# A change to a kernel

A Trainium2 kernel in raw Bass. Each change is traced through the code before it is run; then its result is given, and at the end why.

## The inputs

From the reference program:

~~~python
kernel_name = 'mk_adj_preln_d4_adj_r2_318d94'
~~~

The reference program's inputs, by name, type and shape:

~~~text
x: float32 [2048, 128]
adj: float32 [2048, 2048]
L1_gnn_W: float32 [128, 256]
L1_gnn_b: float32 [128]
L2_gnn_conv_w: float32 [7, 128, 128]
L2_gnn_conv_b: float32 [7, 128]
L2_gnn_pool_w: float32 [3, 128]
L2_gnn_bn_g: float32 [7, 128]
L2_gnn_bn_b: float32 [7, 128]
L3_gnn_weight: float32 [256, 128]
~~~

## The kernel

This version passes the check below. Parts that the changes do not touch are left out, as marked.

~~~python
import concourse.bass as bass
from concourse import mybir
from contextlib import ExitStack
F32 = mybir.dt.float32
F16 = mybir.dt.float16
BF16 = mybir.dt.bfloat16
I32 = mybir.dt.int32
U32 = mybir.dt.uint32
ALU = mybir.AluOpType
ACT = mybir.ActivationFunctionType
AX = mybir.AxisListType
P = 128
N0 = 2048
NL = [N0 >> l for l in range(4)]
TL = [n // P for n in NL]
QL = [max(1, n // 512) for n in NL]
CW = [min(512, n) for n in NL]
# ... lines 18 to 22 left out
GL = [0, 1, 2, 3, 2, 1, 0]
RANKS_BEFORE = {3: 2, 4: 1, 5: 0}
class Banks:
# ... lines 26 to 28 left out
        self.at = {}
        self.turn = {"aux": 0}
    def plan(self, stage, n, banks=None):
        for i in range(n):
            b = banks[i % len(banks)] if banks else 4 + self.turn["aux"] % 4
            if not banks:
                self.turn["aux"] += 1
            self.at[(stage, i)] = (b, self.count[b])
            self.count[b] += 1
    def bank(self, stage, i=0):
        return self.at[(stage, i)][0]
    def wait_free(self, pe, stage, i=0):
        b, nth = self.at[(stage, i)]
        if nth:
            pe.wait_ge(self.free[b], nth)
    def filled(self, ins, stage, i=0):
        ins.then_inc(self.full[self.at[(stage, i)][0]], 1)
    def wait_full(self, eng, stage, i=0):
        b, nth = self.at[(stage, i)]
        eng.wait_ge(self.full[b], nth + 1)
    def read(self, ins, stage, i=0):
        ins.then_inc(self.free[self.at[(stage, i)][0]], 1)
    def wait_read(self, eng, stage, i=0):
        b, nth = self.at[(stage, i)]
        eng.wait_ge(self.free[b], nth + 1)
class Steps:
    def __init__(self, eng, sem):
        self.eng, self.sem, self.n = eng, sem, 0
    def did(self, ins):
        ins.then_inc(self.sem, 1)
        self.n += 1
    def settle(self):
        self.eng.wait_ge(self.sem, self.n)
def graph_stack_kernel(nc, x, adj, sage_w, sage_b, conv_w, conv_b, pool_w, bn_g, bn_b, cat_w, out, debug=None):
    ctx = ExitStack()
    with ctx:
        def sb(name, shape, dt=F32):
            return ctx.enter_context(nc.sbuf_tensor(name, shape, dt))
        sems = {}
        def sem(name):
            if name not in sems:
                sems[name] = ctx.enter_context(nc.semaphore(name))
            return sems[name]
# ... lines 72 to 76 left out
        big = sb("big", [P, 32768])
        mid = sb("mid", [P, 14336])
        def view(base, kb, shape, dt=F32):
            size = 1
            for n in shape:
                size *= n
            words = size * (4 if dt in (F32, I32, U32) else 2) // 4
            a = base[:, int(kb * 256):int(kb * 256) + words]
            if dt != F32:
                a = a.bitcast(dt)
            if len(shape) == 2:
                a = a.rearrange("p (a b) -> p a b", a=shape[0])
            return a
# ... lines 90 to 97 left out
        aT = {1: view(mid, 0, [8, NL[1]]), 2: view(mid, 40, [4, NL[2]]), 3: view(mid, 48, [2, NL[3]])}
# ... lines 99 to 122 left out
        dn_row = {0: view(mid, 40, [N0]), 1: view(mid, 32, [NL[1]]), 2: view(mid, 52, [NL[2]]),
                  3: view(big, 127, [NL[3]])}
        sel_l = [view(big, 32 * j, [16, 1024], F16) for j in range(2)]
        sel_b = [[view(big, 64 + 8 * s + 4 * j, [16, P], F16) for j in range(2)] for s in range(3)]
        g_ring = [view(big, 88 + 8 * s, [N0]) for s in range(3)]
        b_ring = [[view(big, 112 + 8 * s + 4 * j, [N0], F16) for j in range(2)] for s in range(2)]
        gst = [view(big, 96 + 4 * s, [1024]) for s in range(2)]
        bst = [view(big, 104 + 4 * s, [1024]) for s in range(2)]
        nst = [view(big, 88 + 4 * s, [1024]) for s in range(2)]
        zTs = view(big, 112, [1024])
        ys = view(big, 116, [8, P])
        xin = view(big, 120, [1024])
# ... lines 135 to 140 stand in the diff
        xs_s = view(big, 116, [4, P])
        rank_row = {0: view(mid, 50, [N0], F16), 1: view(mid, 48, [NL[1]], F16), 2: view(big, 114, [NL[2]], F16)}
        rank_diag = view(mid, 55, [4, P], F16)
        up_hot = {0: [view(mid, 40 + 4 * s, [N0], F16) for s in range(2)],
                  1: [view(big, 116 + 2 * s, [NL[1]], F16) for s in range(2)],
                  2: [view(big, 116 + 2 * s, [NL[2]], F16) for s in range(2)]}
        feat2 = view(big, 124, [NL[2]])
        feat3 = view(big, 126, [NL[3]])
        def lsel(l):
            return view(big, 64, [TL[l], NL[l + 1]]), view(big, 80, [TL[l], NL[l + 1]])
        ident = sb("ident", [P, P])
        ident16 = sb("ident16", [P, P], F16)
        plus_s = sb("plus_s", [P, P], F16)
        minus_s = sb("minus_s", [P, P], F16)
        ones = sb("ones", [P, P])
# ... lines 156 to 161 stand in the diff
        cols = sb("cols", [P, 24])
        rnorm = sb("rnorm", [P, 6])
        stats = sb("stats", [P, 16, 6])
# ... lines 165 to 175 stand in the diff
        vals = sb("vals", [P, 16])
        rank = [sb(f"rank{l}", [P, TL[l]]) for l in range(3)]
        perm = [sb(f"perm{l}", [P, TL[l] // 2], I32) for l in range(3)]
        permf = sb("permf", [P, 8])
# ... lines 180 to 185 stand in the diff
        bk.plan("msg", 4, accs)
        bk.plan("adjT", 64)
        bk.plan("csum", 1)
# ... lines 189 to 191 left out
        bk.plan("dnrow0", 4)
        bk.plan("out1", 4)
        bk.plan("hT2", 4)
# ... lines 195 to 208 stand in the diff
        for rt in range(4):
            bk.plan(f"selL0_{rt}", 4)
        bk.plan("selB0_0", 4)
        for c in range(8):
# ... lines 213 to 218 left out
            else:
                if c < 7:
                    bk.plan(f"selB0_{c + 1}", 4)
                for half in range(2):
                    bk.plan(f"sel0_{c}_{half}", 1, [2 * (c % 2) + half])
# ... lines 224 to 232 stand in the diff
                for rt in range(TL[l + 1]):
                    bk.plan(f"selL{l}_{rt}", QL[l])
                    bk.plan(f"selB{l}_{rt}", QL[l])
                for c in range(TL[l + 1]):
                    bk.plan(f"sel{l}_{c}", 1, [c % 4])
# ... lines 238 to 248 left out
        levels, down, up, convs = range(4), (1, 2), (2, 1, 0), range(7)
        signals = {
            "ln_mv": [(s, 16) for s in range(4)], "ln_std": [(s, 4) for s in range(4)],
            "ln_r": [(s, 4) for s in range(4)], "ln_h": [(s, 16) for s in range(4)],
            "x_hi": [(s, 4) for s in (1, 3)], "x_lo": [(s, 4) for s in (1, 3)],
            "y_hi": [(g, 16) for g in (0, 6)], "z": [(g, QL[GL[g]]) for g in convs],
            "bn_mv": [(g, 1) for g in convs], "bn_std": [(g, 1) for g in convs],
# ... lines 256 to 267 stand in the diff
            "up_hot_used": [(l, TL[l + 1] - 1) for l in up],
        }
        for r in range(2):
            signals[f"a_out_{r}"] = [(l, 8 * TL[l]) for l in down]
            signals[f"gs_in_{r}"] = signals[f"bs_in_{r}"] = [(l, 8 * TL[l + 1]) for l in down]
        def at(name, stage, n):
            before = 0
            for s, total in signals[name]:
                if s == stage:
                    return sem(name), before + n
                before += total
            raise KeyError((name, stage))
        def aux(stage, i=0):
            return ps[:, bk.bank(stage, i), :]
# ... lines 282 to 287 left out
        def scratch(l):
            if l == 0:
                return srow0, cmp0, pay0, xs0
            return srow_s, cmp_s, pay_s, xs_s
        def blk(t):
            return slice((t % 4) * P, (t % 4 + 1) * P)
        def chunk_tiles(l, q):
            return range(4 * q, min(4 * q + 4, TL[l]))
        def ring_row_in(eng, it):
            eng.wait_ge(sem(f"row_in{it % 4}"), 16 * (it // 4 + 1))
        def sel_read(eng, l, c):
            if l == 1:
                bk.wait_read(eng, f"sel0_{c}_0")
                bk.wait_read(eng, f"sel0_{c}_1")
# ... lines 302 to 308 stand in the diff
            sp.dma_start(x_nat[:, :, :], x.rearrange("(t p) d -> p t d", p=P)).then_inc(sem("x_in"), 16)
            sp.dma_start(vec_rows[0:7, :], conv_b).then_inc(sem("vec_in"), 16)
            sp.dma_start(vec_rows[7:14, :], bn_g).then_inc(sem("vec_in"), 16)
            sp.dma_start(vec_rows[14:21, :], bn_b).then_inc(sem("vec_in"), 16)
            sp.dma_start(vec_rows[21:24, :], pool_w).then_inc(sem("vec_in"), 16)
            sp.dma_start(sagew, sage_w).then_inc(sem("vec_in"), 16)
            for it in range(16):
                if it >= 4:
                    sp.wait_ge(sem("row_used_pe"), it - 3)
                    if it % 2:
                        sp.wait_ge(sem("rows_dve"), (it - 4) // 2 + 1)
                    else:
                        sp.wait_ge(sem("rows_act"), (it - 4) // 2 + 1)
                    sp.wait_ge(sem("colacc"), it - 3)
                sp.dma_start(ring[it % 4], adj[it * P:(it + 1) * P, :]).then_inc(sem(f"row_in{it % 4}"), 16)
                if it == 3:
                    sp.dma_start(cw[:, :, :], conv_w.rearrange("g c o -> c g o")).then_inc(sem("w_in"), 16)
                    sp.dma_start(sageb, sage_b.partition_broadcast(P)).then_inc(sem("bias_in"), 16)
            sp.wait_ge(sem("at_hi"), 64)
            bk.wait_read(sp, "adjT", 60)
            bk.wait_read(sp, "adjT", 61)
            bk.wait_read(sp, "adjT", 62)
            bk.wait_read(sp, "adjT", 63)
            for j in range(2):
                for jt in range(0, 16, 4):
                    sp.dma_start(atp_dram[j][jt * P:(jt + 4) * P, :].rearrange("(t p) k -> p t k", p=P),
                                 atp[j][:, jt:jt + 4, :]).then_inc(sem("at_out"), 16)
            def pay_out(l):
                for q in range(QL[l]):
                    bk.wait_read(sp, f"pay{l}", q)
                sp.dma_start(pay_dram[l].rearrange("(t p) d -> p t d", p=P), scratch(l)[2][:, 0:TL[l], :])\
                    .then_inc(sem("pay_out"), 16)
            def rows_out(l):
                for c in range(TL[l]):
                    sp.wait_ge(*at("unit", l, c + 1))
                    sel_read(sp, l, c)
# ... lines 345 to 351 stand in the diff
                sp.dma_start(at_lo[:, jt:jt + 4, :],
                             atp_dram[1][jt * P:(jt + 4) * P, :].rearrange("(t p) k -> p t k", p=P))\
                    .then_inc(sem("at_lo_back"), 16)
            pay_out(0)
            rows_out(1)
            for half in range(2):
                bk.wait_full(sp, f"sel0_7_{half}")
            for jt in range(0, 16, 4):
                sp.dma_start(at_hi[:, jt:jt + 4, :],
                             atp_dram[0][jt * P:(jt + 4) * P, :].rearrange("(t p) k -> p t k", p=P))\
                    .then_inc(sem("at_hi_back"), 16)
            pay_out(1)
            rows_out(2)
# ... lines 365 to 371 stand in the diff
            at_lo_in(12)
            for q in range(4):
                bk.wait_full(sp, "dnrow0b", q)
            sp.dma_start(catw, cat_w.rearrange("(a c) o -> c a o", a=2)).then_inc(sem("catw_in"), 16)
            for q in range(4):
                bk.wait_read(sp, "out3", q)
                sp.dma_start(out[q * 512:(q + 1) * 512, :].rearrange("(t p) d -> p t d", p=P),
                             x_nat[:, 4 * q:4 * q + 4, :]).then_inc(sem("out"), 16)
            sp.wait_ge(sem("out"), 64)
        @block.gpsimd
        def _(pool):
            for tile in (ident[:, :], ident16[:, :], plus_s[:, :], minus_s[:, :], below):
                nc.gpsimd.memset(tile, 0.0).then_inc(sem("cleared"), 1)
            nc.gpsimd.memset(ones[:, :], 1.0).then_inc(sem("ones"), 1)
            nc.gpsimd.memset(ones_bf[:, :], 1.0).then_inc(sem("ones"), 1)
            nc.gpsimd.memset(ones16[:, :], 1.0).then_inc(sem("ones"), 1)
            pool.wait_ge(sem("cleared"), 5)
            for tile, fill, op in ((ident[:, :], 1.0, ALU.not_equal), (ident16[:, :], 1.0, ALU.not_equal),
                                   (plus_s[:, :], S, ALU.not_equal), (minus_s[:, :], -S, ALU.not_equal),
                                   (below, 1.0, ALU.is_ge)):
                nc.gpsimd.affine_select(out=tile, in_=tile, compare_op=op, fill=fill,
# ... lines 393 to 398 stand in the diff
            pool.wait_ge(sem("consts"), 5)
            for it in range(16):
                ring_row_in(pool, it)
# ... lines 402 to 404 left out
                nc.gpsimd.tensor_tensor(dblk[:, it % 2, :], a[:, it * P:(it + 1) * P], ident[:, :], ALU.add)\
                    .then_inc(sem("dblk"), 1)
                if it:
                    pool.wait_ge(sem("colacc"), it)
                    nc.gpsimd.tensor_tensor(colacc, colacc, a, ALU.add).then_inc(sem("colacc"), 1)
# ... lines 410 to 415 left out
            def gather_features(l):
                pool.wait_ge(*at("pay_out", l, 16))
                for t in range(TL[l + 1]):
                    gather(scratch(l)[3][:, t, :], pay_dram[l], perm[l][:, t:t + 1].bitcast(U32), sem("xs_in"))
            def unit_diag(l, c):
                sel_read(pool, l, c)
                b = aT[l][:, c, c * P:(c + 1) * P]
                nc.gpsimd.affine_select(out=b, in_=b, compare_op=ALU.not_equal, fill=1.0,
                                        base=0, pattern=[[-1, P]], channel_multiplier=1)\
                    .then_inc(sem("unit"), 1)
            pool.wait_ge(*at("bn", 0, 4))
            nc.gpsimd.iota(iota16, pattern=[[1, N0]], base=0, channel_multiplier=0,
                           allow_small_or_imprecise_dtypes=True).then_inc(sem("iota"), 1)
# ... lines 429 to 453 left out
            for l in (1, 2):
                for c in range(TL[l]):
                    sel_read(pool, l, c)
                nc.gpsimd.iota(iota_s, pattern=[[1, 512]], base=0, channel_multiplier=0,
                               allow_small_or_imprecise_dtypes=True).then_inc(sem("iota"), 1)
                bk.wait_read(pool, f"perm{l}")
                pool.wait_ge(*at("aT_out", l, 16 * TL[l]))
                for r in range(2):
                    pool.wait_ge(*at(f"a_out_{r}", l, 16 * TL[l] // 2))
                for rt in range(TL[l + 1]):
                    if rt >= 2:
                        for q in range(QL[l]):
                            bk.wait_full(pool, f"selL{l}_{rt - 2}", q)
                            bk.wait_full(pool, f"selB{l}_{rt - 2}", q)
                    pl = perm[l][:, rt:rt + 1].bitcast(U32)
                    gather(gst[rt % 2][:, 0:NL[l]], a_dram[l], pl, sem(f"gs_in_{rt % 2}"))
                    gather(bst[rt % 2][:, 0:NL[l]], at_dram[l], pl, sem(f"bs_in_{rt % 2}"))
# ... lines 471 to 474 left out
        def _(act):
            def copy_out(stage, i, dst, src, **kw):
                bk.wait_full(act, stage, i)
                bk.read(nc.scalar.activation(dst, src, ACT.Copy, **kw), stage, i)
            def layernorm(s, split):
# ... lines 480 to 484 left out
                def rest(c):
# ... lines 486 to 490 left out
                    if split:
                        act.wait_ge(*at("ln_h", s, 4 * c + 4))
                        nc.scalar.activation(xh[:, 4 * c:4 * c + 4, :], h_nat[:, 4 * c:4 * c + 4, :],
                                             ACT.Copy, scale=S).then_inc(sem("x_hi"), 1)
# ... lines 495 to 500 left out
            nc.scalar.activation(sagewT, aux("setup")[:, 0:256], ACT.Copy).then_inc(sem("sagewT"), 1)
# ... lines 502 to 506 left out
            for it in range(16):
                for q in range(4):
                    bk.wait_full(act, "adjT", 4 * it + q)
                    nc.scalar.activation(at_hi[:, 4 * q:4 * q + 4, it * P:(it + 1) * P],
                                         aux("adjT", 4 * it + q).rearrange("p (a b) -> p a b", a=4),
                                         ACT.Copy, scale=S).then_inc(sem("at_hi"), 1)
# ... lines 513 to 521 left out
            for q in range(4):
                copy_out("msg", q, zT0[:, q * 512:(q + 1) * 512], ps[:, q, :])
            def hT_out(stage):
                for q in range(4):
                    copy_out(stage, q, hT[:, q * 512:(q + 1) * 512], aux(stage, q))
            def product_out(stage):
                for q in range(4):
                    copy_out(stage, q, zT0[:, q * 512:(q + 1) * 512], ps[:, q, :], scale=1.0 / (S * S))
            def degree_root(l):
                act.wait_ge(*at("deg", l, 2))
                nc.scalar.activation(degs[:, 1, 0:TL[l]], degs[:, 0, 0:TL[l]], ACT.Sqrt)\
                    .then_inc(sem("deg_root"), 1)
            def dn_row_out(l, stage):
# ... lines 535 to 542 stand in the diff
                for q in range(QL[l]):
                    bk.wait_full(act, f"y{g}", q)
                    ts = chunk_tiles(l, q)
                    for t in ts:
                        src = aux(f"y{g}", q)[:, blk(t)]
                        if l == 0:
                            nc.scalar.activation(xh[:, t, :], src, ACT.Copy, scale=dny[:, t:t + 1])\
                                .then_inc(sem("y_hi"), 1)
                        else:
# ... lines 552 to 557 stand in the diff
                        copy_out(f"rankrow{up}", q, rank_row[up][:, q * CW[up]:(q + 1) * CW[up]],
                                 aux(f"rankrow{up}", q)[:, 0:CW[up]])
                for q in range(QL[l]):
                    bk.wait_read(act, f"conv{g}", q)
# ... lines 562 to 568 left out
                for q in range(QL[l]):
                    sl = slice(q * w, (q + 1) * w)
                    nc.scalar.activation(bn_out(g)[:, sl], z_of(g)[:, sl], ACT.Identity,
                                         bias=bnp[:, 5:6], scale=bnp[:, 4:5]).then_inc(sem("bn"), 1)
            def pooling(l):
                bk.wait_read(act, f"scol{l}")
                nc.scalar.activation(vals[:, 0:TL[l]], scol[:, 0:TL[l]], ACT.Tanh).then_inc(sem("vals"), 1)
                act.wait_ge(*at("vals", l, 1))
                pay = scratch(l)[2]
                for q in range(QL[l]):
                    bk.wait_full(act, f"pay{l}", q)
                    ts = chunk_tiles(l, q)
                    for t in ts:
                        ins = nc.scalar.activation(pay[:, t, 0:P], aux(f"pay{l}", q)[:, blk(t)],
# ... lines 583 to 603 stand in the diff
            dn_row_out(0, "dnrow0")
            product_out("prod1")
            layernorm(2, False)
            hT_out("hT2")
            conv(0)
            pooling(0)
            def sel_l0(rt):
                for q in range(4):
                    bk.wait_full(act, f"selL0_{rt}", q)
                    nc.scalar.activation(sel_l[0][:, 4 * q:4 * q + 4, rt * P:(rt + 1) * P],
                                         aux(f"selL0_{rt}", q).rearrange("p (a b) -> p a b", a=4), ACT.Copy, scale=S)\
                        .then_inc(sem("sel_hi"), 1)
            def sel_b0(c):
                if c >= 3:
                    for half in range(2):
                        bk.wait_full(act, f"sel0_{c - 3}_{half}")
# ... lines 620 to 641 left out
            def up_natural(l):
                for q in range(QL[l + 1]):
                    n = len(chunk_tiles(l + 1, q))
                    bk.wait_full(act, f"upnat{l}", q)
                    nc.scalar.activation(up_parts[0][:, 4 * q:4 * q + n, :].rearrange("p a b -> p (a b)"),
# ... lines 647 to 655 stand in the diff
                    for rt in range(TL[l + 1]):
                        for q in range(QL[l]):
                            n = len(chunk_tiles(l, q))
                            copy_out(f"selL{l}_{rt}", q, lsel(l)[0][:, 4 * q:4 * q + n, rt * P:(rt + 1) * P],
                                     aux(f"selL{l}_{rt}", q)[:, 0:n * P].rearrange("p (a b) -> p a b", a=n))
                    for c in range(TL[l + 1]):
                        copy_out(f"sel{l}_{c}", 0, aT[l + 1][:, c, :], ps[:, c % 4, 0:NL[l + 1]])
                    kept_features(l)
            for g, l in ((3, 2), (4, 1), (5, 0)):
                up_natural(l)
                if l == 0:
                    dn_row_out(0, "dnrow0b")
# ... lines 668 to 672 left out
        def _(dve):
            own = Steps(dve, sem("dve_own"))
# ... lines 675 to 710 left out
            V.tensor_tensor(degs[:, 0, 0:3], cols[:, 21:24], cols[:, 21:24], ALU.mult).then_inc(sem("pool_sq"), 1)
# ... lines 712 to 735 left out
            def add_message(q):
                bk.wait_full(dve, "msg_nat", q)
                for t in range(4 * q, 4 * q + 4):
                    ins = V.scalar_tensor_tensor(x_nat[:, t, :], aux("msg_nat", q)[:, blk(t)], csum[:, 0, t:t + 1],
                                                 x_nat[:, t, :], ALU.mult, ALU.add)
                bk.read(ins, "msg_nat", q)
                bk.wait_read(dve, "msg_nat", q)
            layernorm(1, add_message, True)
            def degrees(l):
                n = TL[l]
                if l == 0:
                    dve.wait_ge(sem("rows_act"), 8)
# ... lines 748 to 761 stand in the diff
                V.tensor_scalar(degs[:, 0, 0:n], degs[:, 0, 0:n], 1e-30, None, ALU.max).then_inc(sem("deg"), 1)
                dve.wait_ge(*at("deg_root", l, 1))
                own.did(V.reciprocal(degs[:, 1, 0:n], degs[:, 1, 0:n]))
                own.settle()
                V.tensor_tensor(dn[l][:, :], degs[:, 1, 0:n], degs[:, 2, 0:n], ALU.mult).then_inc(sem("dn"), 1)
# ... lines 767 to 789 left out
            def conv(g, stage_dn):
                l, w = GL[g], CW[GL[g]]
                if l == 0:
                    for q in range(4):
                        dve.wait_ge(*at("y_hi", g, 4 * q + 4))
                        dve.wait_ge(sem("dny"), 1)
                        for t in chunk_tiles(0, q):
                            ins = V.scalar_tensor_tensor(xl[:, t, :], aux(f"y{g}", q)[:, blk(t)], dny[:, t:t + 1],
# ... lines 798 to 807 left out
                def scaled(q):
                    bk.wait_read(dve, stage_dn, q)
                    bk.wait_full(dve, f"conv{g}", q)
                    sl = slice(q * w, (q + 1) * w)
# ... lines 812 to 831 left out
            def pooling(l):
                n, w = NL[l], CW[l]
                srow, cmp = scratch(l)[0:2]
                V.tensor_scalar(pool_b, ones[:, :], cols[:, 21 + l:22 + l], None, ALU.mult).then_inc(sem("pool_b"), 1)
                for q in range(QL[l]):
                    bk.wait_full(dve, f"score{l}", q)
                    bk.read(V.tensor_scalar(srow[:, q * w:(q + 1) * w], ps[:, q, 0:w], rnorm[:, l:l + 1], CLAMP,
                                            ALU.mult, ALU.min), f"score{l}", q)
                for q in range(QL[l]):
                    bk.wait_read(dve, f"score{l}", q)
                V.tensor_scalar(srow[:, 0:n], srow[:, 0:n], -CLAMP, None, ALU.max).then_inc(sem("srow"), 1)
# ... lines 843 to 858 stand in the diff
                    own.settle()
# ... lines 860 to 867 stand in the diff
                k = NL[l + 1]
                for t in range(TL[l]):
                    if t >= 2:
                        dve.wait_ge(*at("hot_used", l, t - 1))
                    V.tensor_scalar(hot[t % 2][:, 0:k], iota[:, 0:k], rank[l][:, t:t + 1], None, ALU.is_equal)\
                        .then_inc(sem("hot"), 1)
                bk.wait_full(dve, f"perm{l}")
                if l == 0:
                    own.did(V.tensor_copy(permf[:, :], aux("perm0")[:, 0:8]))
                bk.read(V.tensor_copy(perm[l][:, :], aux(f"perm{l}")[:, 0:TL[l + 1]]), f"perm{l}")
            conv(0, "dnrow0")
# ... lines 879 to 890 left out
            def sel_b0(c):
                if c >= 3:
                    for half in range(2):
                        bk.wait_full(dve, f"sel0_{c - 3}_{half}")
                for q in range(2):
                    bk.wait_full(dve, f"selB0_{c}", 2 + q)
                    bk.read(V.tensor_copy(sel_b[c % 3][1][:, 8 * q:8 * q + 8, :].rearrange("p a b -> p (a b)"),
                                          aux(f"selB0_{c}", 2 + q).bitcast(F16)), f"selB0_{c}", 2 + q)
            own.settle()
# ... lines 900 to 904 left out
            sel_b0(0)
            sel_l0(4)
            for rt in range(5, 8):
# ... lines 908 to 915 stand in the diff
                conv(l, f"dnrow{l}")
                if l < 3:
                    pooling(l)
                    for rt in range(TL[l + 1]):
                        for q in range(QL[l]):
                            n = len(chunk_tiles(l, q))
                            bk.wait_full(dve, f"selB{l}_{rt}", q)
# ... lines 923 to 928 stand in the diff
                hot = up_hot[l]
                for r in range(TL[l + 1]):
                    if r >= 2:
                        dve.wait_ge(*at("up_hot_used", l, r - 1))
                    V.tensor_scalar(hot[r % 2], rank_row[l], index_col[:, r:r + 1], None, ALU.is_equal)\
                        .then_inc(sem("up_hot"), 1)
                    if r == min(1, TL[l + 1] - 1):
                        for q in range(QL[l + 1]):
                            n = len(chunk_tiles(l + 1, q))
                            hi, lo = [part[:, 4 * q:4 * q + n, :].rearrange("p a b -> p (a b)") for part in up_parts]
                            dve.wait_ge(*at("up_hi", l, q + 1))
                            bk.read(V.scalar_tensor_tensor(lo, aux(f"upnat{l}", q)[:, 0:n * P], SY, hi,
                                                           ALU.mult, ALU.subtract), f"upnat{l}", q)
                for q in range(QL[l]):
                    bk.wait_full(dve, f"upin{l}", q)
                    sl = slice(q * CW[l], (q + 1) * CW[l])
# ... lines 945 to 960 left out
        def _(pe):
            T = nc.tensor
            def transposes(stage, q, src, n):
                bk.wait_free(pe, stage, q)
                for i in range(n):
                    ins = T.transpose(aux(stage, q)[:, i * P:(i + 1) * P], src(i), ident[:, :])
                bk.filled(ins, stage, q)
            pe.wait_ge(sem("consts"), 5)
            pe.wait_ge(sem("ones"), 3)
# ... lines 970 to 1013 left out
            def product(stage, ready, correction, passes, hooks={}):
# ... lines 1015 to 1024 left out
                for s, (wait, pairs) in enumerate(passes):
                    wait()
                    last = s == len(passes) - 1
# ... lines 1028 to 1060 left out
            def dense_out(s, w1, w2):
                for q in range(4):
# ... lines 1063 to 1065 left out
                    for t in range(4 * q, 4 * q + 4):
                        o, c = aux(f"out{s}", q)[:, blk(t)], slice(t * P, (t + 1) * P)
                        T.matmul(o, hT[:, c], w1, start=True, stop=False)
                        ins = T.matmul(o, zT0[:, c], w2, start=False, stop=True)
                    bk.filled(ins, f"out{s}", q)
            def repeat_dn(l, stage):
                for q in range(QL[l]):
                    pe.wait_ge(*at("dn_blocks", stage, chunk_tiles(l, q)[-1] + 1))
                    bk.wait_free(pe, stage, q)
                    bk.filled(T.matmul(aux(stage, q)[:, 0:CW[l]], ones[:, :],
                                       diag[:, 0:len(chunk_tiles(l, q)), :].rearrange("p a b -> p (a b)"),
                                       start=True, stop=True), stage, q)
            pe.wait_ge(sem("sagewT"), 1)
            repeat_dn(0, "dnrow0")
# ... lines 1080 to 1085 stand in the diff
                    ready(q)
                    bk.wait_free(pe, f"y{g}", q)
                    for t in chunk_tiles(l, q):
# ... lines 1089 to 1094 stand in the diff
                        ts = chunk_tiles(up, q)
                        pe.wait_ge(*at("rank_diag", up, ts[-1] + 1))
                        bk.wait_free(pe, f"rankrow{up}", q)
                        bk.filled(T.matmul(aux(f"rankrow{up}", q)[:, 0:CW[up]], ones16[:, :],
                                           rank_diag[:, 0:len(ts), :].rearrange("p a b -> p (a b)"),
                                           start=True, stop=True), f"rankrow{up}", q)
                if l == 0:
                    product(f"conv{g}", lambda c: bk.wait_read(pe, f"y{g}", c), plus_s,
                            passes or [(lambda: None, both)])
                    return
                for q in range(QL[l]):
                    bk.wait_free(pe, f"conv{g}", q)
                for q in range(QL[l]):
                    bk.wait_read(pe, f"y{g}", q)
                for q in range(QL[l]):
                    for k in range(TL[l]):
                        last = k == TL[l] - 1
                        if last:
                            for kk in chunk_tiles(l, q):
                                T.matmul(ps[:, q, blk(kk)], ys[:, kk, :], ident[:, :], start=False, stop=False,
# ... lines 1115 to 1121 stand in the diff
                pe.wait_ge(*at("pool_b", l, 1))
                for q in range(QL[l]):
                    pe.wait_ge(*at("bn", l, q + 1))
                    bk.wait_free(pe, f"score{l}", q)
                    bk.filled(T.matmul(ps[:, q, 0:w], pool_b, res[l][:, q * w:(q + 1) * w], start=True, stop=True),
                              f"score{l}", q)
                pe.wait_ge(*at("srow", l, 1))
                bk.wait_free(pe, f"scol{l}")
                for t in range(TL[l]):
                    ins = T.transpose(aux(f"scol{l}")[:, t:t + 1], srow[0:1, t * P:(t + 1) * P], ident[0:1, 0:1])
                bk.filled(ins, f"scol{l}")
                to_natural(f"pay{l}", lambda q: None, res[l], l)
# ... lines 1134 to 1148 stand in the diff
                    for u in range(TL[l + 1]):
                        ins = T.matmul(aux(f"perm{l}")[:, u:u + 1], hot[t % 2][:, u * P:(u + 1) * P],
                                       index16[:, t:t + 1], start=(t == 0 and u == 0),
# ... lines 1152 to 1154 left out
                bk.filled(ins, f"perm{l}")
            def features_transposed(l):
                pe.wait_ge(*at("xs_in", l, 16 * TL[l + 1]))
                for q in range(QL[l + 1]):
                    transposes(f"xs{l}", q, lambda i: scratch(l)[3][:, 4 * q + i, :], len(chunk_tiles(l + 1, q)))
            conv(0, lambda q: bk.wait_read(pe, "hT2", q))
# ... lines 1161 to 1175 left out
            def sel_product(c, halves):
                for q in range(4):
                    bk.wait_read(pe, f"selB0_{c}", q)
                for half in halves:
                    bk.wait_free(pe, f"sel0_{c}_{half}")
# ... lines 1181 to 1206 left out
            for c in range(1, 8):
                if c < 7:
                    sel_b0(c + 1)
                sel_product(c, [0, 1])
# ... lines 1211 to 1224 stand in the diff
                pooling(l)
                rsel, csel = lsel(l)
                for rt in range(TL[l + 1]):
                    pe.wait_ge(*at(f"gs_in_{rt % 2}", l, 16 * (rt // 2 + 1)))
                    for q in range(QL[l]):
                        transposes(f"selL{l}_{rt}", q, lambda i: gst[rt % 2][:, (4 * q + i) * P:(4 * q + i + 1) * P],
                                   len(chunk_tiles(l, q)))
                    pe.wait_ge(*at(f"bs_in_{rt % 2}", l, 16 * (rt // 2 + 1)))
                    for q in range(QL[l]):
                        transposes(f"selB{l}_{rt}", q, lambda i: bst[rt % 2][:, (4 * q + i) * P:(4 * q + i + 1) * P],
                                   len(chunk_tiles(l, q)))
                for rt in range(TL[l + 1]):
                    for q in range(QL[l]):
                        bk.wait_read(pe, f"selL{l}_{rt}", q)
                        bk.wait_read(pe, f"selB{l}_{rt}", q)
                for c in range(TL[l + 1]):
                    bk.wait_free(pe, f"sel{l}_{c}")
# ... lines 1242 to 1246 left out
            for g, l in ((3, 2), (4, 1), (5, 0)):
# ... lines 1248 to 1264 left out
                if l == 0:
                    repeat_dn(0, "dnrow0b")
                    conv(6, lambda q: bk.wait_read(pe, "upin0", q),
                         [(lambda: pe.wait_ge(sem("at_hi_back"), 64), both[:2]),
                          (lambda: pe.wait_ge(sem("at_lo_back"), 64), both[2:])])
                else:
                    conv(g + 1, lambda q: bk.wait_read(pe, f"upin{l}", q))
# ... lines 1272 to 1293 left out
~~~

## The check

Each version is built for the chip and then run in the instruction-level simulator with its race detector on. The run must end, and the outputs must be finite and agree with the reference within bounds. A version can fail by a data race, a semaphore race, a deadlock, NaN or inf, wrong values, a read of memory that it has not written, or a refusal by the build. The simulator fills memory that was never written with NaN and refuses most reads of bytes that still belong to an earlier tile. The race detector takes semaphore waits and drains, with what follows from them, as order. Queue order serves between TensorE's matmuls and transposes, except in the row-tile case below; on another engine it does not order a compute instruction's write after an earlier compute instruction's read, whatever the distance. It also counts as data races, when nothing orders them, two engines on one PSUM bank and 32-partition quadrant, reads included; two matmuls from different row tiles of one tiling mode into one bank and quadrant; and two Pool instructions in which different Q7 cores both read or both write the same 16 partitions, the cores being counted from each operand's start partition. A wait on an engine's compute instruction covers its earlier compute instructions. Most reads of SBUF or PSUM bytes last written under another tensor's name are refused, padding included.

## Change 1, to the kernel above

~~~diff
--- before.py
+++ after.py
@@ -135,6 +135,7 @@
         up_parts = [view(big, 124 + 2 * j, [8, P], F16) for j in range(2)]
         srow_s = view(big, 64, [1024])
         cmp_s = [view(big, 68 + 2 * s, [1024], BF16) for s in range(2)]
+        passed_junk = {0: view(mid, 24, [N0], BF16), 1: view(big, 72, [1024], BF16), 2: view(big, 72, [1024], BF16)}
         hot_s = [view(big, 68 + 2 * s, [512], F16) for s in range(2)]
         iota_s = view(big, 76, [512], F16)
         pay_s = view(big, 120, [8, P])
@@ -156,6 +157,8 @@
         ones_bf = sb("ones_bf", [P, 1], BF16)
         ones16 = sb("ones16", [P, P], F16)
         index16 = sb("index16", [P, 16], F16)
+        later = sb("later", [P, 16])
+        passed = sb("passed", [P, 16])
         eps = sb("eps", [P, 2])
         index_col = sb("index_col", [P, 16])
         cw = sb("cw", [P, 7, P])
@@ -165,11 +168,11 @@
         mv = sb("mv", [P, 16, 2])
         lnp = sb("lnp", [P, 3, 16])
         rows = sb("rows", [P, 16])
+        asum = {1: view(mid, 36, [NL[1]]), 2: view(mid, 50, [NL[2]])}
         csum = sb("csum", [P, 3, 16])
         dn = [sb(f"dn{l}", [P, TL[l]]) for l in range(4)]
         dny = sb("dny", [P, 16])
         degs = sb("degs", [P, 3, 16])
-        rsum = {l: sb(f"rsum{l}", [P, TL[l], 2]) for l in (1, 2, 3)}
         bnst = sb("bnst", [P, 4, 6])
         bnp = sb("bnp", [P, 8])
         scol = sb("scol", [P, 16])
@@ -180,6 +183,10 @@
         full = [sem(f"bank{b}_full") for b in range(8)]
         free = [sem(f"bank{b}_free") for b in range(8)]
         bk = Banks(full, free)
+        def nat_in_conv(l, n):
+            return [(n // 4, n // 2 % 2)] if l == 1 and n % 2 else []
+        def nat_in_pooling(l, t):
+            return {0: [], 1: [(4 + t // 2, t % 2)], 2: [(t, 0)]}[l]
         accs = [0, 1, 2, 3]
         bk.plan("setup", 1)
         bk.plan("pnorm", 1)
@@ -195,14 +202,23 @@
         def plan_gcn(g):
             q = QL[GL[g]]
             bk.plan(f"y{g}", q)
+            if g in (1, 2, 3):
+                bk.plan(f"rowsum{g}", 1)
+                bk.plan(f"dnrow{g}", q)
             if g in RANKS_BEFORE:
                 bk.plan(f"rankrow{RANKS_BEFORE[g]}", QL[RANKS_BEFORE[g]])
             bk.plan(f"conv{g}", q, accs)
+            for n in range(q * TL[GL[g]]):
+                for rt, i in nat_in_conv(g, n):
+                    bk.plan(f"nat{g}_{rt}_{i}", 1)
         def plan_pool(l):
             bk.plan(f"score{l}", QL[l], accs)
             bk.plan(f"scol{l}", 1)
             bk.plan(f"pay{l}", QL[l])
-            bk.plan(f"rank{l}", 1)
+            bk.plan(f"rank{l}", 1, [3])
+            for t in range(TL[l]):
+                for rt, i in nat_in_pooling(l, t):
+                    bk.plan(f"nat{l}_{rt}_{i}", 1)
             bk.plan(f"perm{l}", 1)
         plan_gcn(0)
         plan_pool(0)
@@ -224,9 +240,6 @@
                 if c == 2:
                     bk.plan("xs0", 2)
         for l in (1, 2, 3):
-            for rt in range(TL[l]):
-                bk.plan(f"nat{l}_{rt}", QL[l])
-            bk.plan(f"dnrow{l}", QL[l])
             plan_gcn(l)
             if l < 3:
                 plan_pool(l)
@@ -256,12 +269,13 @@
             "bn_par": [(g, 1) for g in convs], "bn": [(g, QL[GL[g]]) for g in convs],
             "vals": [(l, 1) for l in levels], "rank_diag": [(l, TL[l]) for l in up],
             "srow": [(l, 1) for l in levels], "pool_b": [(l, 1) for l in levels],
-            "cmp": [(l, 3 * TL[l] - 2) for l in levels], "cmp_used": [(l, TL[l] - 1) for l in levels],
+            "cmp": [(l, 2 * TL[l] - 1) for l in levels], "passed": [(l, TL[l] - 1) for l in range(3)],
+ "cmp_used": [(l, TL[l] - 1) for l in levels],
             "deg": [(l, 2) for l in levels],
             "deg_root": [(l, 1) for l in levels], "dn": [(l, 1) for l in levels],
             "dn_blocks": [("dnrow0", 16), ("dnrow1", 8), ("dnrow2", 4), ("dnrow3", 2), ("dnrow0b", 16)],
             "unit": [(l, TL[l]) for l in (1, 2, 3)], "pay_out": [(l, 16) for l in levels],
-            "iota": [(l, 1) for l in levels], "hot": [(l, TL[l]) for l in range(3)],
+            "iota": [(l, 1) for l in levels], "hot": [(l, TL[l]) for l in range(3)], "asum": [(l, TL[l] - 2) for l in down],
             "hot_used": [(l, TL[l] - 1) for l in range(3)],
             "xs_in": [(l, 16 * TL[l + 1]) for l in range(3)], "aT_out": [(l, 16 * TL[l]) for l in down],
             "up_hi": [(l, QL[l + 1]) for l in up], "up_hot": [(l, TL[l + 1]) for l in up],
@@ -302,7 +316,7 @@
             else:
                 bk.wait_read(eng, f"sel{l - 1}_{c}")
         def cmps(l, t):
-            return 3 * (t + 1) - 1 - (1 if t == TL[l] - 1 else 0)
+            return 2 * (t + 1) - (1 if t == TL[l] - 1 else 0)
         block = ctx.enter_context(nc.Block())
         @block.sync
         def _(sp):
@@ -345,7 +359,7 @@
                     sp.dma_start(at_dram[l][c * P:(c + 1) * P, :], aT[l][:, c, :]).then_inc(sem("aT_out"), 16)
                 for rt in range(TL[l]):
                     for q in range(QL[l]):
-                        bk.wait_read(sp, f"nat{l}_{rt}", q)
+                        bk.wait_read(sp, f"nat{l}_{rt}_{q}")
                     sp.dma_start(a_dram[l][rt * P:(rt + 1) * P, :], nst[rt % 2][:, 0:NL[l]])\
                         .then_inc(sem(f"a_out_{rt % 2}"), 16)
             def at_lo_in(jt):
@@ -365,7 +379,6 @@
             pay_out(2)
             for c in range(TL[3]):
                 bk.wait_full(sp, f"sel2_{c}")
-                bk.wait_read(sp, f"nat3_{c}")
             for jt in range(0, 12, 4):
                 at_lo_in(jt)
             bk.wait_full(sp, "upin0", 3)
@@ -393,6 +406,8 @@
                                         base=0, pattern=[[-1, P]], channel_multiplier=1)\
                     .then_inc(sem("consts"), 1)
             nc.gpsimd.iota(index_col[:, :], pattern=[[P, 16]], base=0, channel_multiplier=1,
+                           allow_small_or_imprecise_dtypes=True).then_inc(sem("index_col"), 1)
+            nc.gpsimd.iota(later[:, :], pattern=[[-P, 16]], base=15 * P, channel_multiplier=0,
                            allow_small_or_imprecise_dtypes=True).then_inc(sem("index_col"), 1)
             nc.gpsimd.iota(index16[:, :], pattern=[[P, 16]], base=0, channel_multiplier=1,
                            allow_small_or_imprecise_dtypes=True).then_inc(sem("index_col"), 1)
@@ -535,8 +550,15 @@
                 for q in range(QL[l]):
                     copy_out(stage, q, dn_row[l][:, q * CW[l]:(q + 1) * CW[l]], aux(stage, q)[:, 0:CW[l]],
                              scale=1.0 / (S * SY) if l == 0 else 1.0)
+            def natural(l, rt, q):
+                if rt >= 2 and q == 0:
+                    act.wait_ge(*at(f"a_out_{rt % 2}", l, 16 * (rt // 2)))
+                copy_out(f"nat{l}_{rt}_{q}", 0, nst[rt % 2][:, q * CW[l]:(q + 1) * CW[l]],
+                         aux(f"nat{l}_{rt}_{q}")[:, 0:CW[l]])
             def conv(g):
                 l, w = GL[g], CW[GL[g]]
+                if g in (1, 2, 3):
+                    degree_root(l)
                 act.wait_ge(*at("dn", l, 1))
                 if l == 0:
                     act.wait_ge(sem("dny"), 1)
@@ -552,6 +574,11 @@
                             ins = nc.scalar.activation(ys[:, t, :], src, ACT.Copy, scale=dn[l][:, t:t + 1])
                             if t == ts[-1]:
                                 bk.read(ins, f"y{g}", q)
+                if g in (1, 2, 3):
+                    dn_row_out(l, f"dnrow{l}")
+                for n in range(QL[l] * TL[l]):
+                    for rt, q in nat_in_conv(g, n):
+                        natural(l, rt, q)
                 if g in RANKS_BEFORE:
                     up = RANKS_BEFORE[g]
                     for q in range(QL[up]):
@@ -583,21 +610,22 @@
                                                    ACT.Copy, scale=vals[:, t:t + 1])
                         if t == ts[-1]:
                             bk.read(ins, f"pay{l}", q)
+                cmp = scratch(l)[1]
+                for t in range(TL[l]):
+                    if t < TL[l] - 1:
+                        b = (t + 1) * P
+                        act.wait_ge(*at("cmp", l, cmps(l, t)))
+                        if t:
+                            act.wait_ge(*at("passed", l, t))
+                        nc.scalar.activation(passed_junk[l][:, 0:NL[l] - b], cmp[t % 2][:, b:NL[l]], ACT.Copy,
+                                             accum_out=passed[:, t:t + 1]).then_inc(sem("passed"), 1)
+                    for rt, q in nat_in_pooling(l, t):
+                        natural(l, rt, q)
             def kept_features(l):
                 dst = {0: feat1, 1: feat2, 2: feat3}[l]
                 for q in range(QL[l + 1]):
                     w = CW[l + 1]
                     copy_out(f"xs{l}", q, dst[:, q * w:(q + 1) * w], aux(f"xs{l}", q)[:, 0:w])
-            def natural_rows(l):
-                for rt in range(TL[l]):
-                    if rt >= 2 and l < 3:
-                        act.wait_ge(*at(f"a_out_{rt % 2}", l, 16 * (rt // 2)))
-                    w = CW[l]
-                    for q in range(QL[l]):
-                        bk.wait_full(act, f"nat{l}_{rt}", q)
-                        bk.read(nc.scalar.activation(nst[rt % 2][:, q * w:(q + 1) * w],
-                                                     aux(f"nat{l}_{rt}", q)[:, 0:w], ACT.Copy,
-                                                     accum_out=rsum[l][:, rt, q:q + 1]), f"nat{l}_{rt}", q)
             layernorm(1, True)
             degree_root(0)
             hT_out("hT1")
@@ -647,9 +675,6 @@
                                          aux(f"upnat{l}", q)[:, 0:n * P], ACT.Copy, scale=SY)\
                         .then_inc(sem("up_hi"), 1)
             for l in (1, 2, 3):
-                natural_rows(l)
-                degree_root(l)
-                dn_row_out(l, f"dnrow{l}")
                 conv(l)
                 if l < 3:
                     pooling(l)
@@ -748,14 +773,10 @@
                     dve.wait_ge(sem("rows_dve"), 8)
                     own.did(V.tensor_scalar(degs[:, 0, :], rows[:, :], 2.0, None, ALU.add))
                 else:
-                    for rt in range(n):
-                        for q in range(QL[l]):
-                            bk.wait_read(dve, f"nat{l}_{rt}", q)
-                    if QL[l] == 2:
-                        own.did(V.scalar_tensor_tensor(degs[:, 0, 0:n], rsum[l][:, :, 0], 1.0, rsum[l][:, :, 1],
-                                                       ALU.add, ALU.add))
-                    else:
-                        own.did(V.tensor_scalar(degs[:, 0, 0:n], rsum[l][:, :, 0], 1.0, None, ALU.add))
+                    bk.wait_full(dve, f"rowsum{l}")
+                    bk.read(V.tensor_scalar(degs[:, 0, 0:n], aux(f"rowsum{l}")[:, 0:n], 1.0, None, ALU.add),
+                            f"rowsum{l}")
+                    bk.wait_read(dve, f"rowsum{l}")
                 own.settle()
                 V.tensor_scalar(degs[:, 2, 0:n], degs[:, 0, 0:n], 0.0, None, ALU.is_gt).then_inc(sem("deg"), 1)
                 dve.wait_ge(*at("deg", l, 1))
@@ -843,16 +864,14 @@
                 bk.wait_full(dve, f"scol{l}")
                 bk.read(V.tensor_copy(scol[:, 0:TL[l]], aux(f"scol{l}")[:, 0:TL[l]]), f"scol{l}")
                 bk.wait_read(dve, f"scol{l}")
-                dve.wait_ge(sem("index_col"), 2)
+                dve.wait_ge(sem("index_col"), 3)
                 for t in range(TL[l]):
                     m, a, b = cmp[t % 2], t * P, (t + 1) * P
                     if t >= 2:
                         dve.wait_ge(*at("cmp_used", l, t - 1))
+                        dve.wait_ge(*at("passed", l, t - 1))
                     own.did(V.scalar_tensor_tensor(ties, srow[:, a:b], scol[:, t:t + 1], below,
                                                    ALU.is_equal, ALU.mult))
-                    if a:
-                        V.tensor_scalar(m[:, 0:a], srow[:, 0:a], scol[:, t:t + 1], None, ALU.is_lt)\
-                            .then_inc(sem("cmp"), 1)
                     if b < n:
                         V.tensor_scalar(m[:, b:n], srow[:, b:n], scol[:, t:t + 1], None, ALU.is_le)\
                             .then_inc(sem("cmp"), 1)
@@ -860,8 +879,14 @@
                     V.scalar_tensor_tensor(m[:, a:b], srow[:, a:b], scol[:, t:t + 1], ties, ALU.is_lt, ALU.add)\
                         .then_inc(sem("cmp"), 1)
                     dve.wait_ge(*at("cmp", l, cmps(l, t)))
+                last = TL[l] - 1
+                dve.wait_ge(*at("passed", l, last))
+                own.did(V.tensor_tensor(passed[:, 0:last], later[:, 16 - TL[l]:15], passed[:, 0:last], ALU.subtract))
+                own.did(V.memset(passed[:, last:last + 1], 0.0))
+                own.settle()
                 bk.wait_full(dve, f"rank{l}")
-                bk.read(V.tensor_copy(rank[l][:, :], aux(f"rank{l}")[:, 0:TL[l]]), f"rank{l}")
+                bk.read(V.tensor_tensor(rank[l][:, :], aux(f"rank{l}")[:, 0:TL[l]], passed[:, 0:TL[l]], ALU.add),
+                        f"rank{l}")
                 bk.wait_read(dve, f"rank{l}")
                 dve.wait_ge(*at("iota", l, 1))
                 iota, hot = (iota16, hot0) if l == 0 else (iota_s, hot_s)
@@ -908,8 +933,20 @@
                 sel_l0(rt)
                 sel_l0_low(rt - 1)
             sel_l0_low(7)
+            def add_rows(l, c):
+                dve.wait_ge(*at("unit", l, c + 1))
+                dve.wait_ge(*at("unit", l, c))
+                if c == 1:
+                    ins = V.tensor_tensor(asum[l], aT[l][:, 0, :], aT[l][:, 1, :], ALU.add)
+                else:
+                    dve.wait_ge(*at("asum", l, c - 1))
+                    ins = V.tensor_tensor(asum[l], asum[l], aT[l][:, c, :], ALU.add)
+                ins.then_inc(sem("asum"), 1)
             for c in range(1, 8):
                 sel_b0(c)
+                if c >= 3:
+                    add_rows(1, c - 2)
+            add_rows(1, 6)
             for l in (1, 2, 3):
                 degrees(l)
                 dn_blocks(l, f"dnrow{l}")
@@ -923,6 +960,8 @@
                             bk.read(V.tensor_copy(lsel(l)[1][:, 4 * q:4 * q + n, rt * P:(rt + 1) * P],
                                                   aux(f"selB{l}_{rt}", q)[:, 0:n * P]
                                                   .rearrange("p (a b) -> p a b", a=n)), f"selB{l}_{rt}", q)
+                    for c in range(1, TL[l + 1] - 1):
+                        add_rows(l + 1, c)
             for g, l in ((3, 2), (4, 1), (5, 0)):
                 for q in range(QL[l]):
                     bk.wait_read(dve, f"rankrow{l}", q)
@@ -1080,6 +1119,23 @@
             dense_out(1, sagewT[:, 0:128], sagewT[:, 128:256])
             pe.wait_ge(sem("w_in"), 16)
             h_transposed(2)
+            def natural(l, rt, q):
+                transposes(f"nat{l}_{rt}_{q}", 0, lambda i: aT[l][:, 4 * q + i, rt * P:(rt + 1) * P],
+                           len(chunk_tiles(l, q)))
+            def row_sums(l):
+                for c in range(TL[l]):
+                    pe.wait_ge(*at("unit", l, c + 1))
+                    sel_read(pe, l, c)
+                if l < 3:
+                    pe.wait_ge(*at("asum", l, TL[l] - 2))
+                first = asum[l] if l < 3 else aT[l][:, 0, :]
+                bk.wait_free(pe, f"rowsum{l}")
+                for t in range(TL[l]):
+                    sl = slice(t * P, (t + 1) * P)
+                    o = aux(f"rowsum{l}")[:, t:t + 1]
+                    T.matmul(o, first[:, sl], ones[:, 0:1], start=True, stop=False)
+                    ins = T.matmul(o, aT[l][:, TL[l] - 1, sl], ones[:, 0:1], start=False, stop=True)
+                bk.filled(ins, f"rowsum{l}")
             def conv(g, ready, passes=None):
                 l, w = GL[g], CW[GL[g]]
                 for q in range(QL[l]):
@@ -1089,6 +1145,9 @@
                         ins = T.matmul(aux(f"y{g}", q)[:, blk(t)], xin_of(g)[:, t * P:(t + 1) * P], cw[:, g, :],
                                        start=True, stop=True)
                     bk.filled(ins, f"y{g}", q)
+                if g in (1, 2, 3):
+                    row_sums(l)
+                    repeat_dn(l, f"dnrow{l}")
                 if g in RANKS_BEFORE:
                     up = RANKS_BEFORE[g]
                     for q in range(QL[up]):
@@ -1115,7 +1174,10 @@
                                          skip_group_check=True)
                         ins = T.matmul(ps[:, q, 0:w], ys[:, k, :], aT[l][:, k, q * w:(q + 1) * w],
                                        start=(k == 0), stop=last, skip_group_check=True)
-                    bk.filled(ins, f"conv{g}", q)
+                        if last:
+                            bk.filled(ins, f"conv{g}", q)
+                        for rt, i in nat_in_conv(g, q * TL[l] + k):
+                            natural(l, rt, i)
             def pooling(l):
                 srow, cmp = scratch(l)[0:2]
                 w = CW[l]
@@ -1134,15 +1196,18 @@
                 bk.wait_free(pe, f"rank{l}")
                 for t in range(TL[l]):
                     pe.wait_ge(*at("cmp", l, cmps(l, t)))
-                    for u in range(TL[l]):
+                    for u in range(t, TL[l]):
                         ins = T.matmul(aux(f"rank{l}")[:, u:u + 1], cmp[t % 2][:, u * P:(u + 1) * P], ones_bf[:, :],
                                        start=(t == 0 and u == 0), stop=(t == TL[l] - 1 and u == TL[l] - 1),
                                        skip_group_check=True)
                     if t < TL[l] - 1:
                         ins.then_inc(sem("cmp_used"), 1)
-                bk.filled(ins, f"rank{l}")
+                    else:
+                        bk.filled(ins, f"rank{l}")
+                    for rt, q in nat_in_pooling(l, t):
+                        natural(l, rt, q)
                 hot = hot0 if l == 0 else hot_s
-                pe.wait_ge(sem("index_col"), 2)
+                pe.wait_ge(sem("index_col"), 3)
                 bk.wait_free(pe, f"perm{l}")
                 for t in range(TL[l]):
                     pe.wait_ge(*at("hot", l, t + 1))
@@ -1211,14 +1276,6 @@
                 if c == 2:
                     features_transposed(0)
             for l in (1, 2, 3):
-                for c in range(TL[l]):
-                    pe.wait_ge(*at("unit", l, c + 1))
-                    sel_read(pe, l, c)
-                for rt in range(TL[l]):
-                    for q in range(QL[l]):
-                        transposes(f"nat{l}_{rt}", q, lambda i: aT[l][:, 4 * q + i, rt * P:(rt + 1) * P],
-                                   len(chunk_tiles(l, q)))
-                repeat_dn(l, f"dnrow{l}")
                 conv(l, lambda q: bk.wait_read(pe, f"xs{l - 1}", q))
                 if l == 3:
                     break
~~~

### Trace

1. The hunks in order.
- Views and tiles: `passed_junk` at mid 24 (level 0) and big 72 (levels 1, 2). `later` and `passed` are [P,16] F32. `asum` is at mid 36 and mid 50; `rsum` goes.
- Plans: `rowsum` and `dnrow` move into `plan_gcn`, `nat` becomes one bank per (rt, q) inside conv and pooling, and `rank` goes to bank 3.
- Signals: `cmp` shrinks to 2·TL−1; `passed` and `asum` are new; `cmps` changes.
- SP: new `nat` names, and the nat3 wait goes.
- Pool: `later` iota, a third `index_col` increment.
- ACT: `natural` moves into conv and pooling, `degree_root` and `dn_row_out` into conv; a `passed` loop joins pooling.
- DVE: degrees come from `rowsum`, the lower half of the comparisons goes, the rank is corrected, `add_rows` is new.
- PE: `row_sums`, interleaved `natural`, `for u in range(t, TL[l])`.

2. Rank arithmetic. Row i of tile t marks a later column j with [s_j <= s_i]. The dropped part, for earlier column j and row i, was [s_j < s_i] = 1 − [s_i <= s_j]. Summed over all later i this is (later count) − `passed`. `later[:, k]` is 1920 − 128k. The slice `16 - TL[l]:15` gives (TL−1−t)·128, so level 1 gets 896 down to 128 in 7 columns, matching `last` = 7. Token p of block t is partition p, column t in both `rank` and `passed`. The last column is memset to 0. Values are exact in fp32.

3. Rank matmuls. At t=0 u runs over all columns. `start` is only on (0,0), which clears the bits of bank 3, so the other columns overwrite and then accumulate, as the Trainium skill's PSUM page describes. Column u receives t = 0..u. The final instruction is (last, last), with stop. The interleaved transposes go to banks 4–7, so they do not clear bank 3.

4. `cmp` counts. Each t gives two increments, the last one: 16 tiles give 31, and `cmps(0,15)` = 31. `cmps(1,0)` = 2 and `cmps(1,7)` = 15. ACT waits for both increments of t before reading. DVE reuses a slot at t>=2 after `cmp_used` t−1 and `passed` t−1, meaning both readers of t−2 are done. `hot_s` shares bytes with `cmp_s`; DVE writes it after `passed` last and `rank` full, so both readers have ended.

5. ACT junk output. Could two ACT writes to the junk race? `if t: act.wait_ge(... "passed", l, t)` orders each after its predecessor. Level 1 junk is 72–74 KiB, beside `cmp_s` 68–72 and `iota_s` 76–77. Old `sel_b` data at 72 was read by PE products that precede pooling. Later `lsel` writes follow the rank, permutation, gather and transpose chain. Occupants of mid 24–28 in pooling(0) are left out. The accumulator output is F32; the bf16 output holds only 0 or 1.

6. `passed` and `later` ordering. `dve.wait_ge(sem("index_col"), 3)` follows the `later` iota. The subtraction waits for the last `passed`; `own.settle()` covers it and the memset before the rank add. The next level's ACT write waits on a `cmp` that DVE issues after `wait_read` of rank, closing the write after read. The rank add has one PSUM input and one SBUF input, which VectorE may take.

7. Row sums. DVE trips c=3..7 call `add_rows(1, 1..5)`, then 6: six increments, TL−2 = 6, rows 0..6. PE adds row 7. Level 2 calls c=1,2, covering rows 0..2, with row 3 on PE. Level 3 calls nothing, and `first` is row 0 with row 1 last. Out[m] sums partitions of aT column tP+m, the row sum of A, and +1.0 is kept. Each two-matmul group closes before the next column's start clears the bits; data stays.

8. `add_rows` ordering. It waits for unit c+1 and c. Pool issues each unit after `sel_read`, so the copied row and the diagonal have landed. c>=2 waits for `asum` c−1 before the in-place add. PE waits for the total. `asum[1]` spans mid 36–40 KiB, between `dn_row[1]` (32–36) and `aT[2]` (40–48); `asum[2]` spans 50–52, between `aT[3]` (48–50) and `dn_row[2]` (52–54). Earlier level-0 occupants stand in left-out lines.

9. Could `add_rows` stall DVE into a cycle? At trip c it needs sel0_{c−2} read and its unit. `selB0_c` is already read, so PE can finish product c without DVE. At c=3 units 0 and 1 are needed while PE can reach product 3. The two-product slack leaves no cycle in printed lines; Pool's placement of `unit_diag` is left out.

10. Bank order. Level 1 plan: y×2, rowsum, dnrow×2, conv, nat×8; PE issues the same. The first nat reuses y1_1's bank, the second rowsum's, the fifth the first nat's. dnrow1 chunk 1 reuses y1_0's bank: ACT reads y after `dn`, which depends only on rowsum, so that closes. n=1,3,…,15 yields rt 0..3 with q 0,1; pooling yields rt 4..7. Its nats reuse nat7, scol, pay0, pay1, each read earlier. For g=5, `nat_in_conv(5,n)` is empty on plan, PE and ACT alike.

11. `nst` reuse. ACT at rt>=2, q=0 waits for `a_out` of rt−2. SP issues row DMAs after both chunks are read. SP is in `rows_out(1)` and needs nothing from `pay_out(1)` there, so ACT's wait for rt=6 is served. `lsel(1)[1]` (80–96) overlaps `nst` (88–96), but Pool's gathers wait for all `a_out`, and PE and DVE follow those gathers.

12. Removed waits. SP's nat3 wait protected a level-3 `nst` write that no longer exists; full sel2 covers lsel, gst and bst reads before `at_lo_in`. PE's unit and `sel_read` waits reappear in `row_sums` ahead of all aT reads. DVE's nat waits are replaced by rowsum full, then `wait_read` before `degs` is used. Tile growth is 128 − 112 bytes, negligible.

13. Weighing. No printed place fails. The riskiest new access is the early DVE write of `asum[1]` and its reads of aT rows; the `unit` and `asum` waits close the reads, while the bytes' former owner is unseen. A hidden occupant there or at mid 24–28 would give a race, the main remaining risk. The forecast is a pass.

Verdict before the run: it passes the check (chance of passing: 77 in 100).

### Result

The version passed the check.

## Why change 1 passed

A near version deadlocked:

~~~text
DeadlockException: Deadlock detected!
simulate(): machine quiescent with 41 timeline(s) still parked — deadlock:
  core 0 I-1228: parked on SemWait { wait: SyncWait { sync_type: semaphore, id: 104, ant_name: Some("bank4_full"), wait_mode: sem_ge_imm, wait_value: Some(47), wait_reg: None }, receive_overhead_ns: 8 }
  core 0 I-179: parked on SemWait { wait: SyncWait { sync_type: semaphore, id: 112, ant_name: Some("bank4_free"), wait_mode: sem_ge_imm, wait_value: Some(47), wait_reg: None }, receive_overhead_ns: 0 }
[cut]
~~~

From that version to this one:

~~~diff
--- before.py
+++ after.py
@@ -216,5 +216,5 @@
             bk.plan(f"scol{l}", 1)
             bk.plan(f"pay{l}", QL[l])
-            bk.plan(f"rank{l}", 1)
+            bk.plan(f"rank{l}", 1, [3])
             for t in range(TL[l]):
                 for rt, i in nat_in_pooling(l, t):
~~~

The riskiest place is PE's `pooling(1)`. It opens `rank1` with `bk.wait_free` and calls `bk.filled` only at t = 7, yet runs one `natural` after every t. The line that keeps this safe is `bk.plan(f"rank{l}", 1, [3])`: the transposes rotate over banks 4 to 7, so none needs the bank of the open group. The scores' use of the accumulator banks is read before the rank group starts.

Without `[3]`, the rank takes one auxiliary bank, and the next four plans are the level-1 transposes at t = 0, 1, 2, 3. The fourth returns to the rank's bank. Its `wait_free` needs DVE's rank read, which needs rank full, which PE signals only after t = 7.

The message fits by the code's counting, though it names no engine and some plans are left out. DVE cannot be at its rank wait: at t = 6 it needs `cmp_used` 5, and PE, held after its matmuls of t = 3, has given 4. Likely the two lines are consequences of the stall. With the rank as use 45 of bank 4 (counted from 0) and the transpose at t = 3 as use 46, ACT's `wait_full` for that transpose is 47 and SP's `wait_read` for it is 47, while PE's own free wait, 46, would be in the part that is cut. Level 2 would escape: its fourth transpose comes at t = 3, after `bk.filled`.

The deciding rule comes from the code: `Banks.wait_free` requires the bank's earlier use to have been read, so no later use may be issued before the earlier group is filled. The run shows the cycle closing when the pin is absent.

The trace in hindsight. The forecast was right. Step 10 decided it for bank order: its list of banks reused by the pooling transposes (nat7, scol, pay0, pay1) leaves out the rank, which holds only through the pin. Step 3 put the rank on bank 3 but used that only against cleared bits. Neither asked what a shared bank would do to the wait, and step 13 named `asum[1]` as riskiest instead. Steps 5, 8 and 9 rested partly on left-out lines: occupants at mid 24 to 28, earlier owners of the `asum` bytes, and where Pool calls `unit_diag`. The pass settles those doubts for the simulator's check; a chip run is not run.

To carry over. When work that takes rotating PSUM banks is interleaved into an accumulation group still open on the same engine, count the uses from the group's own slot: if the rotation returns to its bank before the group signals full, the free wait can never be met.
